# A change to a kernel

A Trainium2 kernel in raw Bass. Each change is traced through the code before it is run; then its result is given, and at the end why.

## The inputs

From the reference program:

~~~python
kernel_name = 'mk_lm_tower_d1_tok_ids768_r4_bb73b2'
~~~

The reference program's inputs, by name, type and shape:

~~~text
x: int32 [64, 128]
L0_tok_emb: float32 [50257, 192]
L0_attn_W_qkv: float32 [192, 4608]
L0_attn_b_qkv: float32 [4608]
L0_attn_W_proj: float32 [1536, 192]
L0_attn_b_proj: float32 [192]
L0_ffn_switch_w: float32 [192, 8]
L0_ffn_switch_b: float32 [8]
L0_ffn_w1: float32 [8, 192, 768]
L0_ffn_b1: float32 [8, 768]
L0_ffn_w2: float32 [8, 768, 192]
L0_ffn_b2: float32 [8, 192]
~~~

## The kernel

This version passes the check below. Parts that the changes do not touch are left out, as marked.

~~~python
from contextlib import ExitStack
import concourse.bass as bass
from concourse import mybir
ALU = mybir.AluOpType
ACT = mybir.ActivationFunctionType
AX = mybir.AxisListType
F32 = mybir.dt.float32
F16 = mybir.dt.float16
BF16 = mybir.dt.bfloat16
I32 = mybir.dt.int32
U16 = mybir.dt.uint16
U8 = mybir.dt.uint8
P = 128
B, T = 64, 128
N = B * T
D = 192
HEADS = 8
HD = HEADS * D
DH = D // 2
GT = T // HEADS
G = N // GT
TG = G // P
CG = P // GT
UNIT = 2
CU = P // UNIT
CHUNKS = (G + 1 + CG - 1) // CG
E = 8
F = 768
FC = F // P
# ... lines 30 to 32 left out
MU = MS * CG
FILLS = 8
# ... lines 35 to 41 stand in the diff
BYTES = BIG + 2
PAY = BYTES + 2 * T
def build(nc, x, emb, w_qkv, b_qkv, w_proj, b_proj, sw, sb_, w1, b1, w2, b2, out):
    ctx = ExitStack()
    with ctx:
        def sb(name, shape, dt=F32):
            return ctx.enter_context(nc.sbuf_tensor(name, shape, dt))
# ... lines 49 to 56 stand in the diff
        AREA = 2 * 3 * HD
        area = sb("area", [P, AREA])
        wqkv_s = area[0:DH + 1, :].rearrange("p (h n) -> p h n", h=2)
# ... lines 60 to 62 left out
        w1_s = sb("w1_s", [DH + 1, 2, E, F])
        w2_s = sb("w2_s", [P, FC, E, D])
        b2_s = sb("b2_s", [E, D])
        WORK = 8192
        work = sb("work", [P, WORK])
        ident = sb("ident", [P, P])
        ident_h = sb("ident_h", [P, P], F16)
# ... lines 70 to 75 stand in the diff
        iota_rb = sb("iota_rb", [P, P], F16)
        iota_1h = sb("iota_1h", [P, P], F16)
        iota_f = sb("iota_f", [P, P])
# ... lines 79 to 127 left out
        mult = sb("mult", [P, 1])
        cur = sb("cur", [P, NCOL])
        cols = sb("cols", [P, CHUNKS + 1, NCOL])
        zl = sb("zl", [P, 1])
        zl_row = sb("zl_row", [GT, P])
        emb_t = sb("emb_t", [P, D])
# ... lines 134 to 147 stand in the diff
        zero0 = sb("zero0", [P, D + 2])
        bz = zero0[:, 0:D]
# ... lines 150 to 153 left out
        banks = [ctx.enter_context(nc.psum_tensor(f"bank{i}", [P, 512], F32)) for i in range(8)]
        mm = banks[0:4]
        ps_s = banks[4:6]
        ps_t = banks[6]
        ps_m = banks[7]
        ps_y = ps_m[:, 0:D]
        ps_x = ps_m[:, D:D + P]
# ... lines 161 to 166 stand in the diff
        ps_from = ps_s[1][:, 0:FROM]
        ps_zl = ps_m[:, 0:1]
        ps_zrow = ps_m[0:GT, 8:8 + P]
# ... lines 170 to 174 left out
        used = [0]
        def cut(base, n):
            a = used[0]
            used[0] += n
            assert used[0] <= base.shape[1]
            return base[:, a:a + n]
# ... lines 181 to 184 left out
        used[0] = 0
# ... lines 186 to 190 left out
        vp = cut(work, CG * D).rearrange("p (g v) -> p g v", g=CG)
        ex = cut(work, CG * P).rearrange("p (g l) -> p g l", g=CG)
        pt = at_k[:, 0:CG * P].rearrange("p (g l) -> p g l", g=CG)
# ... lines 194 to 202 stand in the diff
        tied = cut(area, P // 2).bitcast(F16)
# ... lines 204 to 210 stand in the diff
        kept = cut(area, GT)
        z_out = cut(area, GT)
        v_h = cut(area, 1).bitcast(F16)[:, 0:1]
        sc = cut(area, 24)
        si = cut(area, 4).bitcast(I32)
        acc3 = cut(area, 3)
        add3 = cut(area, 3)
        slot_i = cut(area, 1).bitcast(I32)
# ... lines 219 to 224 stand in the diff
        s_small_in = sem("s_small_in")
        s_w1_in = sem("s_w1_in")
        s_w2_in = sem("s_w2_in")
# ... lines 228 to 267 left out
        s_lmax = sem("s_lmax")
        s_lexp = sem("s_lexp")
        s_bx = sem("s_bx")
        s_bx_out = sem("s_bx_out")
        s_z0_mm = sem("s_z0_mm")
        s_bz = sem("s_bz")
        s_fill_out = sem("s_fill_out")
        s_cur = sem("s_cur")
# ... lines 276 to 282 stand in the diff
        s_acc3_mm = sem("s_acc3_mm")
# ... lines 284 to 290 stand in the diff
        s_cz_mm = sem("s_cz_mm")
        s_yo_mm = sem("s_yo_mm")
# ... lines 293 to 299 left out
        s_pool_steps = sem("s_pool_steps")
        block = ctx.enter_context(nc.Block())
# ... lines 302 to 311 stand in the diff
            sp.dma_start(x_i[B:2 * B, :], x).then_inc(s_x_in, 16)
            sp.dma_start(wqkv_s[0:DH, 0, :], w_qkv[0:DH, :]).then_inc(s_wqkv_in, 16)
            sp.dma_start(wqkv_s[0:DH, 1, :], w_qkv[DH:D, :]).then_inc(s_wqkv_in, 16)
# ... lines 315 to 321 stand in the diff
            sp.wait_ge(s_counts, 1)
            n = sp.value_load(counts_i[0:1, 0:1], min_val=1, max_val=CHUNKS)
# ... lines 324 to 345 stand in the diff
        @block.gpsimd
        def _(pool):
            def iota(out_, pattern, base, mult_):
                return pool.iota(out_, pattern, base=base, channel_multiplier=mult_, allow_small_or_imprecise_dtypes=True)
            iota(row_i[:, 0:1], [[0, 1]], 0, 1)
            pool.memset(c128[:, :], 128.0)
            pool.drain().then_inc(s_rows_set, 1)
            iota(ibase[0:B, :], [[1, B]], 1, 0)
            iota(ibase[B:2 * B, :], [[1, B]], 1 + B, 0)
            pool.drain()
# ... lines 356 to 358 left out
            pool.drain()
            pool.memset(reset_g[:, :, 0:1], 0.0)
            pool.affine_select(out=ident_h[:, :], in_=ident_h[:, :], compare_op=ALU.not_equal, fill=1.0, base=0,
                               pattern=[[-1, P]], channel_multiplier=1)
            pool.drain()
            for h in range(2):
                pool.affine_select(out=before_h[B * h:B * (h + 1), :].rearrange("p (h b) -> p h b", h=2),
                                   in_=ones_h[B * h:B * (h + 1), :].rearrange("p (h b) -> p h b", h=2),
                                   compare_op=ALU.is_gt, fill=0.0, base=-h, pattern=[[1, 2], [2, B]], channel_multiplier=-2)
                iota(gid_h[B * h:B * (h + 1), :], [[1, TG]], 1 + TG * h, 2 * TG)
            pool.drain()
            pool.drain().then_inc(s_order, 1)
# ... lines 371 to 373 left out
            iota(iota_ru[:, :], [[1, CU], [0, UNIT]], 1, 0)
            iota(iota_rb[:, :], [[CG, CG], [0, GT]], 1, 0)
# ... lines 376 to 381 stand in the diff
            pool.memset(zero0[:, :], 0.0)
            pool.memset(cz[:, :], 0.0)
            pool.drain()
            pool.memset(halfm[0:CU, :], -2.0)
            pool.memset(halfm[CU:P, :], -1.0)
            pool.drain()
# ... lines 388 to 392 left out
            pool.drain()
            pool.memset(xt[DH:DH + 1, 0, :], 1.0)
            pool.memset(xft[DH:DH + 1, 0, :], 1.0)
            pool.drain()
# ... lines 397 to 399 left out
            pool.affine_select(out=ident[:, :], in_=ident[:, :], compare_op=ALU.not_equal, fill=1.0, base=0,
                               pattern=[[-1, P]], channel_multiplier=1)
            pool.affine_select(out=lead_h[:, :].rearrange("p (h u) -> p h u", h=2), in_=lead_h[:, :].rearrange("p (h u) -> p h u", h=2),
                               compare_op=ALU.not_equal, fill=1.0, base=0, pattern=[[0, 2], [-UNIT, CU]], channel_multiplier=1)
            pool.drain().then_inc(s_consts, 1)
# ... lines 405 to 410 left out
            for k in range(1, MS):
# ... lines 412 to 414 left out
                pool.drain()
            pool.tensor_scalar(slot_of[:, 2:3], slot_of[:, 1:2], -float(CG), None, ALU.mult)
            pool.drain()
            pool.tensor_tensor(slot_of[:, 3:4], slot_of[:, 0:1], slot_of[:, 2:3], ALU.add)
            pool.drain()
            pool.tensor_scalar(units[:, :, :], unit_of[:, :, :], slot_of[:, 3:4], None, ALU.is_equal)
            pool.tensor_scalar(others[:, :, :], others[:, :, :], slot_of[:, 1:2], -1e30, ALU.is_equal, ALU.mult)
            pool.drain()
            pool.tensor_scalar(unit_of[:, :, :], units[:, :, :], -1.0, 1.0, ALU.mult, ALU.add)
            pool.drain()
            pool.tensor_tensor(others[:, :, :], others[:, :, :],
                               unit_of[:, :, :].rearrange("p (o j) k -> p o (j k)", o=1).to_broadcast([MU, MS, P]), ALU.mult)
            pool.drain().then_inc(s_mask, 1)
            def deviation(s, count):
                pool.wait_ge(s_var, count)
                pool.sem_inc(s_pool_steps, 1)
                pool.tensor_scalar(s[:, 9:10], s[:, 7:8], EPS, None, ALU.add)
                pool.drain()
# ... lines 433 to 435 left out
            with pool.Fori(0, n) as c:
                pool.wait_ge(s_id, c + 1)
                pool.sem_inc(s_pool_steps, 1)
# ... lines 439 to 445 stand in the diff
                pool.sem_inc(s_pool_steps, 1)
                pool.wait_ge(s_fill_out, 16 * FILLS)
                pool.indirect_dma_start(out_halves, bass.IndirectOffsetOnAxis(ap=slot_i[:, 0:1], axis=0), yo, None,
# ... lines 449 to 457 left out
            pool.sem_inc(s_pool_steps, 1)
# ... lines 459 to 461 left out
        def _(se):
            se.dma_start(bproj_s[:, :], b_proj.rearrange("(o n) -> o n", o=1)).then_inc(s_small_in, 16)
            se.dma_start(wsw_s[0:DH, :, :], sw.rearrange("(h p) e -> p h e", h=2)).then_inc(s_small_in, 16)
            se.dma_start(wsw_s[DH:DH + 1, 0, :], sb_.rearrange("(o n) -> o n", o=1)).then_inc(s_small_in, 16)
            se.dma_start(wproj_s[:, :, :], w_proj.rearrange("(j p) d -> p j d", p=DH)).then_inc(s_wproj_in, 16)
            se.dma_start(w1_s[0:DH, 0, :, :], w1[:, 0:DH, :].rearrange("e p f -> p e f")).then_inc(s_w1_in, 16)
            x_bytes = x_i.bitcast(U8).rearrange("p (t k) -> p t k", k=4)
            se.wait_ge(s_x_in, 32)
            for t in range(TG):
                se.activation(pay[:, t, BYTES:BYTES + T], x_bytes[:, :, 1], ACT.Copy, scale=256.0)
                last = se.copy(pay[:, t, BYTES + T:PAY], x_bytes[:, :, 0])
# ... lines 473 to 475 left out
            with se.Fori(0, n) as c:
# ... lines 477 to 482 left out
                se.wait_ge(s_act_tiles, c * 9 + 12)
                se.dma_start(v_d, vn).then_inc(s_v_stored, 16)
                for i in range(4):
                    k = 3 + 2 * i
                    se.wait_ge(s_tile_mm, c * 15 + k + 1)
                    se.copy(qt[:, i % 2, :, 4 * (i // 2):4 * (i // 2) + 4, :].rearrange("p g j r -> p j g r"),
                            mm[k % 4][0:DH, :].rearrange("p (j g r) -> p j g r", j=4, g=CG)).then_inc(s_act_tiles, 1)
                se.wait_ge(s_v_stored, c * 16 + 16)
# ... lines 491 to 493 left out
                for half in range(2):
                    se.wait_ge(s_max, c * 2 + half + 1)
                    for g in range(4 * half, 4 * half + 4):
                        last = se.activation(ex[:, g, :], ps_s[half][:, P * (g % 4):P * (g % 4 + 1)], ACT.Exp, bias=sm[:, 1, g:g + 1])
                    last.then_inc(s_exp, 1)
                for half in range(2):
                    se.wait_ge(s_pt_mm, c * 2 + half + 1)
                    se.copy(pt[:, 4 * half:4 * half + 4, :].rearrange("p g a -> p (g a)"), ps_t[:, :]).then_inc(s_pt, 1)
                for i in range(2):
                    k = 11 + 2 * i
                    se.wait_ge(s_tile_mm, c * 15 + k + 1)
                    se.copy(ot[:, 0, :, 64 * i:64 * i + 64].rearrange("p j (g r) -> p g j r", r=GT),
# ... lines 506 to 516 stand in the diff
                    se.copy(yo[:, 4 * i * D:(4 * i + 2) * D], mm[2 * i][:, 0:2 * D]).then_inc(s_yo_act, 1)
            se.wait_ge(s_az, n)
            se.copy(zt[:, 10:GT, :], az[:, :].rearrange("p (r d) -> p r d", r=1).to_broadcast([P, GT - 10, D])).then_inc(s_zt_act, 1)
            se.nop()
        @block.tensor
        def _(pe):
# ... lines 523 to 531 left out
            for t in range(TG):
                last = pe.matmul(ps_s[0][:, 0:3], ones_h[:, :], cls[:, :, t], start=t == 0, stop=t == TG - 1)
            last.then_inc(s_rank_mm, 1)
# ... lines 535 to 537 left out
            def run_idle(k):
                for i in range(k):
                    pe.matmul(mm[3][:, :], ones_h[:, :], pay[:, :, :].rearrange("p t k -> p (t k)")[:, 0:512], start=True, stop=True)
# ... lines 541 to 544 left out
            def bank_left(c, k):
                prev = LEFT[k]
                base = 0 if k < 4 else 1
# ... lines 548 to 555 left out
            with pe.Fori(0, n) as c:
                pe.wait_ge(s_pick, c + 1)
                for t in range(TG):
                    pe.matmul(ps_from, pick[:, t, :], pay[:, t, 0:FROM], start=t == 0, stop=t == TG - 1)
                    last = pe.matmul(ps_row, pick[:, t, :], pay[:, t, FROM:PAY], start=t == 0, stop=t == TG - 1)
# ... lines 561 to 564 left out
                for t in range(TG):
                    last = pe.matmul(ps_zrow, gid_h[:, t:t + 1].to_broadcast([P, GT]), pick_z[:, t, :], start=t == 0, stop=t == TG - 1)
# ... lines 567 to 579 left out
                for i in range(8):
# ... lines 581 to 583 left out
                    for j in range(4):
                        a = which * HD + (4 * jb + j) * D + half * DH
                        o_ = mm[k % 4][0:DH, P * j:P * (j + 1)]
                        pe.matmul(o_, wqkv_s[:, 0, a:a + DH], xt[:, 0, :], start=True, stop=False)
                        last = pe.matmul(o_, wqkv_s[0:DH, 1, a:a + DH], xt[0:DH, 1, :], start=False, stop=True)
# ... lines 589 to 594 left out
                for half in range(2):
                    pe.matmul(ps_s[half][:, :], sides[:, half, :], others[:, :, :].rearrange("p s n -> p (s n)"), start=True, stop=False,
                              skip_group_check=True)
                    for g in range(4 * half, 4 * half + 4):
                        o_ = ps_s[half][:, P * (g % 4):P * (g % 4 + 1)]
                        for h in range(2):
                            last = pe.matmul(o_, qt[:, h, g, :, :].rearrange("p j r -> p (j r)"),
# ... lines 602 to 604 left out
                for half in range(2):
                    pe.wait_ge(s_p, c * 2 + half + 1)
                    pe.wait_ge(s_pt, c * 2 + half + 1)
                    for g in range(4 * half, 4 * half + 4):
                        last = pe.transpose(ps_t[:, P * (g % 4):P * (g % 4 + 1)], ex[:, g, :], ident[:, :])
                    last.then_inc(s_pt_mm, 1)
                pe.wait_ge(s_v_moved, c * 128 + 256)
                for i in range(4):
# ... lines 613 to 616 left out
                    for g in range(4 * gq, 4 * gq + 4):
                        last = pe.matmul(mm[k % 4][0:DH, P * (g % 4):P * (g % 4 + 1)],
                                         vp[:, g, half * DH:(half + 1) * DH], pt[:, g, :], start=True, stop=True)
                    last.then_inc(s_tile_mm, 1)
# ... lines 621 to 625 left out
                for j in range(HEADS):
                    for half in range(2):
                        last = pe.matmul(ps_y, ot[:, half, j, :], wproj_s[:, 2 * j + half, :],
                                         start=False, stop=j == HEADS - 1 and half == 1)
                last.then_inc(s_y_mm, 1)
                run_idle(11)
                pe.wait_ge(s_xf, c + 1)
                turn_rows(xf, ps_x, ps_x2).then_inc(s_xft_mm, 1)
# ... lines 634 to 660 stand in the diff
                    r = 2 * i + a
                    last = pe.matmul(mm[i][:, D * a:D * (a + 1)], lhs[:, 2 * r:2 * r + 2, :].rearrange("p h u -> p (h u)"), rhs,
# ... lines 663 to 700 stand in the diff
                for i in range(4):
                    rows_out(i, sel_k, acc, True).then_inc(s_yo_mm, 1)
            pe.nop()
        @block.vector
        def _(dve):
            def then(ins):
                dve.drain()
# ... lines 708 to 794 left out
            with dve.Fori(0, n) as c:
# ... lines 796 to 837 left out
                for i in range(4):
                    k = 4 + 2 * i
                    dve.wait_ge(s_tile_mm, c * 15 + k + 1)
                    dve.tensor_copy(kt[:, i % 2, :, 4 * (i // 2):4 * (i // 2) + 4, :].rearrange("p g j r -> p j g r"),
                                    mm[k % 4][0:DH, :].rearrange("p (j g r) -> p j g r", j=4, g=CG)).then_inc(s_dve_tiles, 1)
                dve.wait_ge(s_mrow_mm, c + 1)
                dve.tensor_copy(mrow[:, :], ps_t[:, 0:P]).then_inc(s_mrow, 1)
# ... lines 845 to 859 left out
                for i in range(2):
                    k = 12 + 2 * i
                    dve.wait_ge(s_tile_mm, c * 15 + k + 1)
                    dve.tensor_copy(ot[:, 1, :, 64 * i:64 * i + 64].rearrange("p j (g r) -> p g j r", r=GT),
# ... lines 864 to 870 stand in the diff
                dve.wait_ge(s_l_mm, c + 1)
                then(dve.tensor_reduce(rt[:, 0:1], ps_l, AX.X, ALU.max))
                dve.tensor_scalar(rt[:, 1:2], rt[:, 0:1], -1.0, None, ALU.mult)
                dve.tensor_scalar(rt[:, 24:32], ps_l, rt[:, 0:1], float(E), ALU.is_lt, ALU.mult).then_inc(s_lmax, 1)
# ... lines 875 to 885 stand in the diff
                dve.sem_inc(s_bz, 1)
            dve.memset(acc3, 0.0)
# ... lines 888 to 911 stand in the diff
                    then(dve.tensor_scalar(tmp_a, gb, src[:, 2:3], None, ALU.is_gt))
                    then(dve.scalar_tensor_tensor(out=tmp_a, in0=pb, scalar=src[:, 0:1], in1=tmp_a, op0=ALU.is_equal, op1=ALU.mult))
                    then(dve.scalar_tensor_tensor(out=tmp_a, in0=pb, scalar=src[:, 0:1], in1=tmp_a, op0=ALU.is_lt, op1=ALU.add))
# ... lines 915 to 918 left out
                dve.scalar_tensor_tensor(out=tied, in0=rb, scalar=route, in1=tmp_a, op0=ALU.is_equal, op1=ALU.mult).then_inc(s_ahead, 1)
# ... lines 920 to 924 left out
                dve.tensor_scalar(sc[:, 4:5], p0, prob, many, ALU.is_lt, ALU.mult)
                dve.tensor_tensor(tie_p, tie_p, same, ALU.mult)
                then(dve.scalar_tensor_tensor(out=more, in0=more, scalar=float(GT), in1=over_p, op0=ALU.mult, op1=ALU.add))
# ... lines 928 to 938 stand in the diff
                then(dve.tensor_scalar(room, room, -1.0, float(CAP), ALU.mult, ALU.add))
                then(dve.scalar_tensor_tensor(out=paired(kept), in0=halves(ps_t[:, 0:GT]), scalar=room, in1=halves(zrow), op0=ALU.is_lt, op1=ALU.mult))
# ... lines 941 to 943 left out
                lead_ps = ps_t[:, GT + 1:GT + 2]
                dve.wait_ge(s_moved, (n + j) * 16)
# ... lines 946 to 959 stand in the diff
                dve.tensor_scalar(left, tot3[:, 0:1], -1.0, float(CAP), ALU.mult, ALU.add)
                then(dve.tensor_tensor(both, tot3[:, 1:2], mz[:, :], ALU.add))
                then(dve.tensor_scalar(left, left, 0.0, both, ALU.max, ALU.min))
                then(dve.tensor_tensor(si[:, 0:1], left, tot3[:, 2:3], ALU.subtract))
# ... lines 964 to 970 stand in the diff
                                              accum_out=sc[0:GT, 18:19]))
                dve.tensor_scalar(sc[:, 15:16], sc[:, 13:14], -NOWHERE, NOWHERE, ALU.mult, ALU.add)
                dve.tensor_scalar(sc[0:GT, 16:17], pcol[0:GT, :], part[0:GT, :], None, ALU.is_lt)
                then(dve.tensor_scalar(sc[0:GT, 19:20], sc[0:GT, 18:19], float(GT), pcol[0:GT, :], ALU.mult, ALU.add))
                dve.scalar_tensor_tensor(out=zslot_i, in0=sc[:, 13:14], scalar=sc[:, 14:15], in1=sc[:, 15:16], op0=ALU.mult, op1=ALU.add)
# ... lines 976 to 985 stand in the diff
                dve.drain().then_inc(s_az, 1)
                for i in range(2):
                    dve.wait_ge(s_yo_mm, j * 4 + 2 * i + 2)
                    dve.tensor_copy(yo[:, (4 * i + 2) * D:(4 * i + 4) * D], mm[2 * i + 1][:, 0:2 * D]).then_inc(s_yo_dve, 1)
                then(dve.tensor_copy(cur[:, :], cols[:, bass.ds(j + 1, 1), :].rearrange("p o k -> p (o k)")))
                dve.sem_inc(s_cur, 1)
            dve.tensor_copy(zt[:, 0:10, :], az[:, :].rearrange("p (r d) -> p r d", r=1).to_broadcast([P, 10, D])).then_inc(s_zt_dve, 1)
# ... lines 993 to 1009 left out
~~~

## The check

Each version is built for the chip and then run in the instruction-level simulator with its race detector on. The run must end, and the outputs must be finite and agree with the reference within bounds. A version can fail by a data race, a semaphore race, a deadlock, NaN or inf, wrong values, a read of memory that it has not written, or a refusal by the build. The simulator fills memory that was never written with NaN and refuses most reads of bytes that still belong to an earlier tile.

## Change 1, to the kernel above

~~~diff
--- before.py
+++ after.py
@@ -35,7 +35,10 @@
 EPS = 1e-5
 NOWHERE = 65536.0
 PAD = 65535
-NCOL = 24
+NCOL = 28
+TILE = 32
+SLOTS = 12 * TILE
+SPARE = 3
 GID, RANKZ, KIND = GT, GT + 1, GT + 2
 FROM = GT + 4
 BIG = FROM + GT
@@ -49,8 +52,7 @@
         def sem(name):
             return ctx.enter_context(nc.semaphore(name))
         v_d = nc.dram_tensor("v_d", (P, HD), F32, kind="Internal").ap()
-        bx_d = nc.dram_tensor("bx_d", (CHUNKS * P, 2 * D), F32, kind="Internal").ap()
-        xft_d = nc.dram_tensor("xft_d", (CHUNKS * DH, 2 * P), F32, kind="Internal").ap()
+        bx_d = nc.dram_tensor("bx_d", (CHUNKS * P, 2 * D + 1), F32, kind="Internal").ap()
         out_rows = out.rearrange("b t d -> (b t) d")
         out_halves = out.rearrange("b (g r) d -> (b g) (r d)", r=HALF)
         out_groups = out.rearrange("b (g r) d -> (b g) (r d)", r=GT)
@@ -70,6 +72,9 @@
         ones = sb("ones", [P, P])
         ones_h = sb("ones_h", [P, P], F16)
         before_h = sb("before_h", [P, P], F16)
+        lower_h = sb("lower_h", [P, P], F16)
+        iota_s = sb("iota_s", [P, SLOTS], F16)
+        pcol3 = sb("pcol3", [P, 3])
         first = sb("first", [P, P])
         lead_h = sb("lead_h", [P, P], F16)
         iota_ru = sb("iota_ru", [P, P], F16)
@@ -134,14 +139,20 @@
         h_cur = sb("h_cur", [P, D])
         h1 = sb("h1", [P, D])
         xn = sb("xn", [P, D])
-        bx = sb("bx", [P, 2 * D + 2])
+        bx = sb("bx", [P, 2 * D + 3])
         xf = bx[:, 0:D]
-        bm = bx[:, D:2 * D]
+        bm = bx[:, D + 1:2 * D + 1]
+        bx_p = bx[:, 2 * D + 1:2 * D + 2]
+        bx_r = bx[:, 2 * D + 2:2 * D + 3]
         xt = sb("xt", [DH + 1, 2, P])
         xft = sb("xft", [DH + 1, 2, P])
         st = sb("st", [P, 12])
         st2 = sb("st2", [P, 12])
         rt = sb("rt", [P, 40])
+        onehot = sb("onehot", [P, E], F16)
+        spill = sb("spill", [P, 4, E])
+        place_s = sb("place_s", [P, 6])
+        extra_i = sb("extra_i", [1, SPARE], I32)
         sm = sb("sm", [P, 4, CG])
         mrow = sb("mrow", [P, P])
         mdiag = sb("mdiag", [P, P])
@@ -161,6 +172,10 @@
         ps_x2 = ps_m[:, D + P:D + 2 * P]
         ps_l = ps_m[:, D + 2 * P:D + 2 * P + E]
         ps_z0 = ps_m[:, 0:D + 2]
+        ps_cum = ps_m[:, D + 16:D + 16 + E]
+        ps_cnt = ps_m[:, D + 16 + E:D + 16 + 2 * E]
+        ps_o = ps_m[:, 0:D]
+        ps_acc = ps_s[0][:, 0:D]
         ps_rank = ps_m[:, 0:3 * TG]
         ps_tot = ps_m[:, 32:35]
         ps_row = ps_t[:, 0:PAY - FROM]
@@ -194,9 +209,14 @@
         ot = at_q[0:DH, :].rearrange("p (h j t) -> p h j t", h=2, j=HEADS)
         used[0] = 0
         hg = cut(area, 2 * F).rearrange("p (a f) -> p a f", a=2)
+        ht = cut(area, F).rearrange("p (f s) -> p f s", f=FC)
+        xs = cut(area, 2 * SLOTS)[0:DH + 1, :].rearrange("p (h s) -> p h s", h=2)
+        perm = cut(area, SLOTS)
+        back = cut(area, 3 * P).rearrange("p (g t) -> p g t", g=3)
+        o_sb = cut(area, 3 * D).rearrange("p (g d) -> p g d", g=3)
+        xp = cut(area, D)
         acc = cut(area, D)
         yo = cut(area, HALF * D)
-        zt = cut(area, GT * D).rearrange("p (r d) -> p r d", r=GT)
         sel_b = cut(area, GT * CU).rearrange("p (s u) -> p s u", s=GT)
         sel_k = cut(area, GT * CU).rearrange("p (s u) -> p s u", s=GT)
         ahead = cut(area, P // 2).bitcast(F16)
@@ -204,7 +224,6 @@
         tmp_a = cut(area, P)
         tmp_b = cut(area, P)
         src = cut(area, 8)
-        w8 = cut(area, E)
         turned_e = cut(area, P)[0:E, :]
         zexc = cut(area, GT // 2).bitcast(F16)
         zinc = cut(area, GT)
@@ -219,6 +238,10 @@
         zslot_i = cut(area, 1).bitcast(I32)
         bslot_i = cut(area, 1).bitcast(I32)
         zsel = cut(area, P)[0:GT, :]
+        used[0] = 0
+        w1_x = cut(work, SPARE * 2 * F)[0:DH + 1, :].rearrange("p (t h f) -> p t h f", t=SPARE, h=2)
+        w2_x = cut(work, SPARE * FC * D).rearrange("p (t f d) -> p t f d", t=SPARE, f=FC)
+        zt = work[:, 0:GT * D].rearrange("p (r d) -> p r d", r=GT)
         s_x_in = sem("s_x_in")
         s_wqkv_in = sem("s_wqkv_in")
         s_wproj_in = sem("s_wproj_in")
@@ -276,7 +299,23 @@
         s_cur_in = sem("s_cur_in")
         s_turn_mm = sem("s_turn_mm")
         s_onehot = sem("s_onehot")
-        s_b2_mm = sem("s_b2_mm")
+        s_route = sem("s_route")
+        s_cnt_mm = sem("s_cnt_mm")
+        s_perm = sem("s_perm")
+        s_extra = sem("s_extra")
+        s_xs_mm = sem("s_xs_mm")
+        s_xs_act = sem("s_xs_act")
+        s_xs_dve = sem("s_xs_dve")
+        s_back = sem("s_back")
+        s_w1_x = sem("s_w1_x")
+        s_w2_x = sem("s_w2_x")
+        s_ht_mm = sem("s_ht_mm")
+        s_ht_act = sem("s_ht_act")
+        s_ht_dve = sem("s_ht_dve")
+        s_o_act = sem("s_o_act")
+        s_o_dve = sem("s_o_dve")
+        s_acc_mm = sem("s_acc_mm")
+        s_act_steps = sem("s_act_steps")
         s_ahead = sem("s_ahead")
         s_ahead_mm = sem("s_ahead_mm")
         s_acc3 = sem("s_acc3")
@@ -284,7 +323,6 @@
         s_h_mm = sem("s_h_mm")
         s_hg = sem("s_hg")
         s_o_mm = sem("s_o_mm")
-        s_o_read = sem("s_o_read")
         s_sel_b = sem("s_sel_b")
         s_sel_k = sem("s_sel_k")
         s_c = sem("s_c")
@@ -302,10 +340,9 @@
         @block.sync
         def _(sp):
             sp.sem_inc(s_v_moved, 128)
-            sp.sem_inc(s_bx_out, 32)
+            sp.sem_inc(s_bx_out, 16)
             sp.sem_inc(s_pt, 1)
-            sp.sem_inc(s_cur_in, 32)
-            sp.sem_inc(s_o_read, 2)
+            sp.sem_inc(s_cur_in, 16)
             sp.sem_inc(s_yo_act, 2)
             sp.sem_inc(s_yo_dve, 2)
             sp.dma_start(x_i[0:B, :], x).then_inc(s_x_in, 16)
@@ -315,7 +352,8 @@
             sp.dma_start(wqkv_s[DH:DH + 1, 0, :], b_qkv.rearrange("(o n) -> o n", o=1)).then_inc(s_wqkv_in, 16)
             sp.wait_ge(s_moved, 16)
             sp.dma_start(w1_s[0:DH, 1, :, :], w1[:, DH:D, :].rearrange("e p f -> p e f")).then_inc(s_w1_in, 16)
-            sp.dma_start(w1_s[DH:DH + 1, 0, :, :], b1.rearrange("(o e) f -> o e f", o=1)).then_inc(s_w1_in, 16)
+            for h in range(2):
+                sp.dma_start(w1_s[DH:DH + 1, h, :, :], b1.rearrange("(o e) f -> o e f", o=1)).then_inc(s_w1_in, 16)
             sp.dma_start(b2_s[:, :], b2).then_inc(s_w2_in, 16)
             for f in range(FC):
                 sp.dma_start(w2_s[:, f, :, :], w2.rearrange("e (c p) d -> c p e d", p=P)[f]).then_inc(s_w2_in, 16)
@@ -324,22 +362,20 @@
             with sp.Fori(0, n) as c:
                 sp.wait_ge(s_bx, c + 1)
                 sp.sem_inc(s_sp_steps, 1)
-                sp.dma_start(bx_d[bass.ds(c * P, P), :], bx[:, 0:2 * D]).then_inc(s_bx_out, 16)
-                sp.dma_start(xft_d[bass.ds(c * DH, DH), :], xft[0:DH, :, :].rearrange("p h t -> p (h t)")).then_inc(s_bx_out, 16)
+                sp.dma_start(bx_d[bass.ds(c * P, P), :], bx[:, 0:2 * D + 1]).then_inc(s_bx_out, 16)
             sp.wait_ge(s_bz, n)
             sp.sem_inc(s_sp_steps, 1)
             for i in range(FILLS):
                 rows = N // FILLS
                 sp.dma_start(out_rows[i * rows:(i + 1) * rows, :].rearrange("(p r) d -> p r d", p=P),
                              bz.rearrange("p (r d) -> p r d", r=1).to_broadcast([P, rows // P, D])).then_inc(s_fill_out, 16)
-            sp.wait_ge(s_bx_out, n * 32 + 32)
+            sp.wait_ge(s_bx_out, n * 16 + 16)
             sp.sem_inc(s_sp_steps, 1)
             with sp.Fori(0, n) as j:
                 sp.wait_ge(s_yo_mm, j * 4 + 4)
                 sp.sem_inc(s_sp_steps, 1)
-                sp.dma_start(bx[:, 0:2 * D], bx_d[bass.ds(j * P, P), :]).then_inc(s_cur_in, 16)
-                sp.dma_start(xft[0:DH, :, :].rearrange("p h t -> p (h t)"), xft_d[bass.ds(j * DH, DH), :]).then_inc(s_cur_in, 16)
-            sp.wait_ge(s_cur_in, n * 32 + 32)
+                sp.dma_start(bx[:, 0:2 * D + 1], bx_d[bass.ds(j * P, P), :]).then_inc(s_cur_in, 16)
+            sp.wait_ge(s_cur_in, n * 16 + 16)
             sp.sem_inc(s_sp_steps, 1)
             sp.wait_ge(s_fill_out, 16 * FILLS)
             sp.nop()
@@ -376,6 +412,11 @@
             iota(iota_1h[:, :], [[1, P]], 1, 0)
             iota(iota_c[:, :, :], [[0, 2], [1, T]], 1, 0)
             iota(iota_f[:, :], [[1, P]], 0, 0)
+            iota(iota_s[:, :], [[1, SLOTS]], 0, 0)
+            iota(pcol3[:, :], [[P, 3]], 0, 1)
+            pool.memset(bx[:, D:D + 1], 1.0)
+            pool.affine_select(out=lower_h[:, :], in_=ones_h[:, :], compare_op=ALU.is_gt, fill=0.0, base=0,
+                               pattern=[[1, P]], channel_multiplier=-1)
             iota(pcol[:, :], [[0, 1]], 0, 1)
             pool.memset(m16[:, :], 0.0)
             pool.memset(flags[:, :], 0.0)
@@ -439,7 +480,14 @@
                 pool.indirect_dma_start(emb_t[:, :], None, emb, bass.IndirectOffsetOnAxis(ap=idi[:, 0:1], axis=0)).then_inc(s_moved, 16)
                 deviation(st, c * 2 + 1)
                 deviation(st2, c * 2 + 2)
+            pool.wait_ge(s_w2_in, 16 * (FC + 1))
             with pool.Fori(0, n) as j:
+                pool.wait_ge(s_extra, j + 1)
+                pool.sem_inc(s_pool_steps, 1)
+                for t in range(SPARE):
+                    e = pool.value_load(extra_i[0:1, t:t + 1], min_val=0, max_val=E - 1)
+                    last = pool.tensor_copy(w2_x[:, t, :, :], w2_s[:, :, bass.ds(e, 1), :].rearrange("p f e d -> p f (e d)"))
+                last.then_inc(s_w2_x, 1)
                 pool.wait_ge(s_yo_act, j * 2 + 4)
                 pool.sem_inc(s_pool_steps, 1)
                 pool.wait_ge(s_yo_dve, j * 2 + 4)
@@ -506,11 +554,37 @@
                             mm[k % 4][0:DH, :].rearrange("p (g j r) -> p g j r", g=4, j=HEADS)).then_inc(s_act_tiles, 1)
                 se.wait_ge(s_lmax, c + 1)
                 se.activation(rt[:, 8:16], ps_l, ACT.Exp, bias=rt[:, 1:2], accum_out=rt[:, 2:3]).then_inc(s_lexp, 1)
+            def spare_first(t):
+                e = se.value_load(extra_i[0:1, t:t + 1], min_val=0, max_val=E - 1)
+                return se.copy(w1_x[:, t, :, :], w1_s[:, :, bass.ds(e, 1), :].rearrange("p h e f -> p h (e f)"))
+            def gelu(j, g):
+                for i in range(2):
+                    se.wait_ge(s_h_mm, j * 6 + 2 * g + i + 1)
+                    se.activation(hg[:, g % 2, 384 * i:384 * (i + 1)], mm[2 * (g % 2) + i][:, 0:384], ACT.Gelu).then_inc(s_hg, 1)
+            def hidden_turned(j, g, parts):
+                for i in range(parts):
+                    se.wait_ge(s_ht_mm, j * 6 + 2 * g + i + 1)
+                    se.copy(ht[:, 3 * i:3 * i + 3, :].rearrange("p f s -> p (f s)"), ps_s[i][:, 0:384]).then_inc(s_ht_act, 1)
+            def out_stored(j, g):
+                se.wait_ge(s_o_mm, j * 3 + g + 1)
+                se.copy(o_sb[:, g, :], ps_o).then_inc(s_o_act, 1)
+            se.wait_ge(s_w1_in, 64)
             with se.Fori(0, n) as j:
-                for e in range(E):
-                    for i in range(2):
-                        se.wait_ge(s_h_mm, j * 16 + 2 * e + i + 1)
-                        se.activation(hg[:, e % 2, 384 * i:384 * (i + 1)], mm[2 * (e % 2) + i][:, 0:384], ACT.Gelu).then_inc(s_hg, 1)
+                se.wait_ge(s_xs_mm, j + 1)
+                se.copy(xs[0:DH, 0, :], ps_s[0][0:DH, 0:SLOTS]).then_inc(s_xs_act, 1)
+                se.wait_ge(s_extra, j + 1)
+                se.sem_inc(s_act_steps, 1)
+                for t in range(SPARE - 1):
+                    spare_first(t)
+                gelu(j, 0)
+                spare_first(SPARE - 1).then_inc(s_w1_x, 1)
+                hidden_turned(j, 0, 2)
+                gelu(j, 1)
+                gelu(j, 2)
+                out_stored(j, 0)
+                hidden_turned(j, 1, 2)
+                out_stored(j, 1)
+                hidden_turned(j, 2, 1)
                 se.wait_ge(s_moved, (n + j) * 16)
                 for i in range(2):
                     se.wait_ge(s_yo_mm, j * 4 + 2 * i + 1)
@@ -634,27 +708,43 @@
                 pe.wait_ge(s_xft, c + 1)
                 pe.matmul(ps_l, xft[:, 0, :], wsw_s[:, 0, :], start=True, stop=False)
                 pe.matmul(ps_l, xft[0:DH, 1, :], wsw_s[0:DH, 1, :], start=False, stop=True).then_inc(s_l_mm, 1)
+                run_idle(5)
+                pe.wait_ge(s_route, c + 1)
+                pe.matmul(ps_cum, lower_h[:, :], onehot[:, :], start=True, stop=True)
+                pe.matmul(ps_cnt, ones_h[:, :], onehot[:, :], start=True, stop=True).then_inc(s_cnt_mm, 1)
+                pe.wait_ge(s_bx, c + 1)
+                pe.matmul(ps_z0, first[:, :], bx[:, D + 1:2 * D + 3], start=True, stop=True).then_inc(s_z0_mm, 1)
                 run_idle(8)
-                pe.wait_ge(s_bx, c + 1)
-                pe.matmul(ps_z0, first[:, :], bx[:, D:2 * D + 2], start=True, stop=True).then_inc(s_z0_mm, 1)
-            pe.wait_ge(s_w1_in, 48)
+            pe.wait_ge(s_w1_in, 64)
             pe.wait_ge(s_w2_in, 16 * (FC + 1))
-            def hidden(j, e):
+            def first_of(g, t, h, i):
+                k_ = DH + h
+                fs = slice(384 * i, 384 * (i + 1))
+                return w1_s[0:k_, h, 4 * g + t, fs] if g < 2 else w1_x[0:k_, t, h, fs]
+            def second_of(g, t, f):
+                return w2_s[:, f, 4 * g + t, :] if g < 2 else w2_x[:, t, f, :]
+            def tiles(g):
+                return 4 if g < 2 else SPARE
+            def hidden(g):
                 for i in range(2):
-                    if e > 1:
-                        pe.wait_ge(s_hg, j * 16 + 2 * (e - 2) + i + 1)
-                    bank = mm[2 * (e % 2) + i]
+                    bank = mm[2 * (g % 2) + i]
+                    for h in range(2):
+                        for t in range(tiles(g)):
+                            a = P * g + TILE * t
+                            last = pe.matmul(bank[TILE * t:TILE * (t + 1), 0:384], xs[0:DH + h, h, a:a + TILE], first_of(g, t, h, i),
+                                             start=h == 0, stop=h == 1)
+                    last.then_inc(s_h_mm, 1)
+            def turn_hidden(j, g):
+                for i in range(2):
+                    pe.wait_ge(s_hg, j * 6 + 2 * g + i + 1)
                     for f in range(3):
-                        fs = slice(P * (3 * i + f), P * (3 * i + f + 1))
-                        o_ = bank[:, P * f:P * (f + 1)]
-                        pe.matmul(o_, w1_s[:, 0, e, fs], xft[:, 0, :], start=True, stop=False)
-                        last = pe.matmul(o_, w1_s[0:DH, 1, e, fs], xft[0:DH, 1, :], start=False, stop=True)
-                    last.then_inc(s_h_mm, 1)
-            def expert_out(j, e):
-                pe.wait_ge(s_hg, j * 16 + 2 * e + 2)
-                pe.wait_ge(s_o_read, j * 8 + e + 1)
+                        last = pe.transpose(ps_s[i][:, P * f:P * (f + 1)], hg[:, g % 2, P * (3 * i + f):P * (3 * i + f + 1)], ident[:, :])
+                    last.then_inc(s_ht_mm, 1)
+            def expert_out(g):
                 for f in range(FC):
-                    last = pe.matmul(ps_s[e % 2][:, 0:D], hg[:, e % 2, P * f:P * (f + 1)], w2_s[:, f, e, :], start=f == 0, stop=f == FC - 1)
+                    for t in range(tiles(g)):
+                        last = pe.matmul(ps_o[TILE * t:TILE * (t + 1), :], ht[:, f, TILE * t:TILE * (t + 1)], second_of(g, t, f),
+                                         start=f == 0, stop=f == FC - 1)
                 last.then_inc(s_o_mm, 1)
             def rows_out(i, lhs, rhs, opened):
                 for a in range(2):
@@ -663,38 +753,51 @@
                                      start=not opened and a == 0, stop=opened, skip_group_check=True)
                 return last
             with pe.Fori(0, n) as j:
-                pe.wait_ge(s_cur_in, j * 32 + 32)
+                pe.wait_ge(s_cur_in, j * 16 + 16)
                 pe.wait_ge(s_yo_act, j * 2 + 2)
                 pe.wait_ge(s_yo_dve, j * 2 + 2)
-                hidden(j, 0)
+                pe.wait_ge(s_perm, j + 1)
+                pe.matmul(ps_s[0][0:DH, 0:SLOTS], bx[:, 0:DH], perm, start=True, stop=True)
+                pe.matmul(ps_s[1][0:DH + 1, 0:SLOTS], bx[:, DH:D + 1], perm, start=True, stop=True).then_inc(s_xs_mm, 1)
                 pe.wait_ge(s_cur, j + 1)
-                for i in range(3):
-                    last = pe.transpose(ps_t[:, P * i:P * (i + 1)], cur[:, i:i + 1].to_broadcast([P, P]), ident[:, :])
+                for i, k in enumerate((0, 1, 2, 24)):
+                    last = pe.transpose(ps_t[:, P * i:P * (i + 1)], cur[:, k:k + 1].to_broadcast([P, P]), ident[:, :])
                 last.then_inc(s_turn_mm, 1)
-                hidden(j, 1)
-                pe.wait_ge(s_onehot, j + 1)
-                pe.matmul(ps_m[:, 0:D], turned_e[:, :], b2_s[:, :], start=True, stop=True).then_inc(s_b2_mm, 1)
-                expert_out(j, 0)
-                hidden(j, 2)
+                pe.wait_ge(s_xs_act, j + 1)
+                pe.wait_ge(s_xs_dve, j + 1)
+                hidden(0)
+                hidden(1)
+                turn_hidden(j, 0)
+                pe.wait_ge(s_w1_x, j + 1)
+                hidden(2)
+                pe.wait_ge(s_ht_act, j * 5 + 2)
+                expert_out(0)
                 pe.wait_ge(s_ahead, j + 1)
                 pe.matmul(ps_t[:, 0:GT], tied[:, :], zexc[:, :], start=True, stop=True)
                 pe.matmul(ps_t[:, GT:GT + 1], ahead[:, :], ones_h[:, 0:1], start=True, stop=True)
                 pe.matmul(ps_t[:, GT + 1:GT + 2], lead_h[:, :], v_h[:, :], start=True, stop=True).then_inc(s_ahead_mm, 1)
-                expert_out(j, 1)
-                hidden(j, 3)
+                turn_hidden(j, 1)
+                pe.wait_ge(s_ht_act, j * 5 + 4)
+                pe.wait_ge(s_o_act, j * 2 + 1)
+                expert_out(1)
                 pe.wait_ge(s_acc3, j + 1)
                 pe.matmul(ps_t[:, GT + 2:GT + 5], ones[:, :], acc3, start=True, stop=True).then_inc(s_acc3_mm, 1)
-                expert_out(j, 2)
-                for e in range(4, E):
-                    hidden(j, e)
-                    expert_out(j, e - 1)
+                turn_hidden(j, 2)
                 pe.wait_ge(s_sel_b, j + 1)
-                pe.wait_ge(s_hg, j * 16 + 14)
-                rows_out(0, sel_b, bm, False)
-                rows_out(1, sel_b, bm, False)
-                expert_out(j, E - 1)
-                rows_out(2, sel_b, bm, False)
-                rows_out(3, sel_b, bm, False)
+                for i in range(4):
+                    rows_out(i, sel_b, bm, False)
+                pe.wait_ge(s_w2_x, j + 1)
+                pe.wait_ge(s_ht_act, j * 5 + 5)
+                pe.wait_ge(s_ht_dve, j + 1)
+                pe.wait_ge(s_o_act, j * 2 + 2)
+                expert_out(2)
+                pe.wait_ge(s_onehot, j + 1)
+                pe.wait_ge(s_back, j + 1)
+                pe.matmul(ps_acc, turned_e[:, :], b2_s[:, :], start=True, stop=False)
+                pe.matmul(ps_acc, back[:, 0, :], o_sb[:, 0, :], start=False, stop=False)
+                pe.matmul(ps_acc, back[:, 1, :], o_sb[:, 1, :], start=False, stop=False)
+                pe.wait_ge(s_o_dve, j + 1)
+                pe.matmul(ps_acc, back[:, 2, :], o_sb[:, 2, :], start=False, stop=True).then_inc(s_acc_mm, 1)
                 pe.wait_ge(s_c, j + 1)
                 pe.wait_ge(s_sel_k, j + 1)
                 pe.matmul(ps_m[:, 256:256 + D], first[:, :], acc, start=True, stop=True).then_inc(s_cz_mm, 1)
@@ -864,7 +967,7 @@
                                     mm[k % 4][0:DH, :].rearrange("p (g j r) -> p g j r", g=4, j=HEADS)).then_inc(s_dve_tiles, 1)
                 dve.wait_ge(s_y_mm, c + 1)
                 then(dve.tensor_tensor(h1[:, :], h_cur[:, :], ps_y, ALU.add))
-                dve.wait_ge(s_bx_out, c * 32 + 32)
+                dve.wait_ge(s_bx_out, c * 16 + 16)
                 norm(xf, h1[:, :], st2, c * 2 + 2).then_inc(s_xf, 1)
                 dve.wait_ge(s_xft_mm, c + 1)
                 turned(xft).then_inc(s_xft, 1)
@@ -875,11 +978,31 @@
                 dve.drain()
                 then(dve.tensor_tensor(rt[:, 24:32], rt[:, 24:32], iota_f[:, 0:E], ALU.add))
                 then(dve.tensor_reduce(cur[:, 1:2], rt[:, 24:32], AX.X, ALU.min))
-                dve.tensor_copy(bx[:, 2 * D + 1:2 * D + 2], cur[:, 1:2])
+                dve.tensor_scalar(onehot[:, :], iota_f[:, 0:E], cur[:, 1:2], None, ALU.is_equal).then_inc(s_route, 1)
+                dve.tensor_copy(bx_r, cur[:, 1:2])
                 dve.wait_ge(s_lexp, c + 1)
                 then(dve.reciprocal(cur[:, 0:1], rt[:, 2:3]))
-                dve.tensor_copy(bx[:, 2 * D:2 * D + 1], cur[:, 0:1])
+                dve.tensor_copy(bx_p, cur[:, 0:1])
                 dve.scalar_tensor_tensor(out=bm, in0=xf, scalar=cur[:, 0:1], in1=h1[:, :], op0=ALU.mult, op1=ALU.add).then_inc(s_bx, 1)
+                base, spare_base, at_s, jump, shift, offs_s = (place_s[:, k:k + 1] for k in range(6))
+                more_t, upto, below, part_s = (spill[:, k, :] for k in range(4))
+                dve.tensor_scalar(base, cur[:, 1:2], float(TILE), None, ALU.mult)
+                dve.tensor_scalar(spare_base, cur[:, 1:2], -float(TILE), float(TILE * (E - 1)), ALU.mult, ALU.add)
+                dve.wait_ge(s_cnt_mm, c + 1)
+                then(dve.tensor_scalar(more_t, ps_cnt, float(TILE), None, ALU.is_gt))
+                then(dve.scalar_tensor_tensor(out=more_t, in0=ps_cnt, scalar=float(2 * TILE), in1=more_t, op0=ALU.is_gt, op1=ALU.add))
+                dve.scalar_tensor_tensor(out=part_s, in0=ps_cum, scalar=1.0, in1=onehot[:, :], op0=ALU.mult, op1=ALU.mult, accum_out=at_s)
+                then(dve.scalar_tensor_tensor(out=more_t, in0=ps_cnt, scalar=float(3 * TILE), in1=more_t, op0=ALU.is_gt, op1=ALU.add))
+                then(dve.tensor_tensor_scan(upto, ones[:, 0:E], more_t, 0.0, ALU.mult, ALU.add))
+                then(dve.tensor_tensor(below, upto, more_t, ALU.subtract))
+                then(dve.scalar_tensor_tensor(out=part_s, in0=below, scalar=float(TILE), in1=onehot[:, :], op0=ALU.mult, op1=ALU.mult, accum_out=jump))
+                then(dve.tensor_tensor(shift, jump, spare_base, ALU.add))
+                then(dve.scalar_tensor_tensor(out=offs_s, in0=at_s, scalar=float(TILE), in1=shift, op0=ALU.is_ge, op1=ALU.mult))
+                then(dve.scalar_tensor_tensor(out=cur[:, 24:25], in0=at_s, scalar=base, in1=offs_s, op0=ALU.add, op1=ALU.add))
+                for t in range(SPARE):
+                    last = dve.scalar_tensor_tensor(out=part_s, in0=upto, scalar=t + 0.5, in1=ones[:, 0:E], op0=ALU.is_lt, op1=ALU.mult,
+                                                    accum_out=cur[:, 25 + t:26 + t])
+                    dve.drain()
                 dve.tensor_copy(cols[:, bass.ds(c + 1, 1), :].rearrange("p o k -> p (o k)"), cur[:, :])
                 dve.wait_ge(s_z0_mm, c + 1)
                 then(dve.scalar_tensor_tensor(out=zero0[:, :], in0=ps_z0, scalar=cur[:, 7:8], in1=zero0[:, :], op0=ALU.mult, op1=ALU.add))
@@ -888,24 +1011,26 @@
             dve.drain().then_inc(s_cur, 1)
             prob, route, gid, many, zb, us, lead = (cur[:, k:k + 1] for k in range(7))
             zrow = cur[:, 8:8 + GT]
-            pb, rb, gb = (ps_t[:, P * i:P * (i + 1)] for i in range(3))
+            pb, rb, gb, sb_t = (ps_t[:, P * i:P * (i + 1)] for i in range(4))
             def paired(a):
                 return a.rearrange("p (r h) -> p h r", h=2)
             def halves(a):
                 return a.rearrange("p (h r) -> p h r", h=2)
-            def add_expert(j, e):
-                dve.drain()
-                dve.wait_ge(s_o_mm, j * 8 + e + 1)
-                return dve.scalar_tensor_tensor(out=acc, in0=ps_s[e % 2][:, 0:D], scalar=w8[:, e:e + 1], in1=acc, op0=ALU.mult, op1=ALU.add)
             with dve.Fori(0, n) as j:
-                dve.tensor_scalar(w8, iota_f[:, 0:E], route, prob, ALU.is_equal, ALU.mult)
+                dve.tensor_scalar(perm, iota_s[:, :], cur[:, 24:25], None, ALU.is_equal).then_inc(s_perm, 1)
+                dve.tensor_scalar(extra_i[:, :], cur[0:1, 25:25 + SPARE], float(E - 1), None, ALU.min).then_inc(s_extra, 1)
                 dve.tensor_copy(v_h, lead)
                 dve.tensor_copy(paired(z_out), halves(zrow))
                 dve.memset(ahead, 0.0)
                 then(dve.tensor_tensor_scan(zinc, over(ones[:, 0:1], [GT]), zrow, 0.0, ALU.mult, ALU.add))
                 dve.tensor_tensor(zexc, zinc, zrow, ALU.subtract)
+                dve.wait_ge(s_xs_mm, j + 1)
+                dve.tensor_copy(xs[:, 1, :], ps_s[1][0:DH + 1, 0:SLOTS]).then_inc(s_xs_dve, 1)
                 dve.wait_ge(s_turn_mm, j + 1)
                 dve.tensor_scalar(turned_e, rb[0:E, :], pcol[0:E, :], None, ALU.is_equal).then_inc(s_onehot, 1)
+                for g in range(3):
+                    last = dve.tensor_scalar(back[:, g, :], sb_t, pcol3[:, g:g + 1], None, ALU.is_equal)
+                last.then_inc(s_back, 1)
                 dve.drain()
                 with dve.Fori(0, n) as c:
                     then(dve.tensor_copy(src, cols[:, bass.ds(c + 1, 1), 0:8].rearrange("p o k -> p (o k)")))
@@ -928,11 +1053,8 @@
                 dve.tensor_tensor(more, more, same, ALU.mult)
                 dve.tensor_tensor(add3[:, 0:1], sc[:, 4:5], same, ALU.mult)
                 dve.tensor_tensor(add3[:, 1:2], tie_p, many, ALU.mult)
-                dve.wait_ge(s_cur_in, j * 32 + 32)
-                dve.wait_ge(s_b2_mm, j + 1)
-                then(dve.tensor_tensor(acc, ps_m[:, 0:D], xf, ALU.subtract))
-                dve.tensor_scalar(acc, acc, prob, None, ALU.mult)
-                add_expert(j, 0).then_inc(s_o_read, 1)
+                dve.wait_ge(s_cur_in, j * 16 + 16)
+                dve.tensor_scalar(xp, xf, prob, None, ALU.mult)
                 dve.wait_ge(s_ahead_mm, j + 1)
                 room = sc[:, 5:6]
                 then(dve.tensor_tensor(room, ps_t[:, GT:GT + 1], more, ALU.add))
@@ -946,14 +1068,11 @@
                 dve.tensor_scalar(sc[:, 7:8], lead_ps, 0.0, NOWHERE, ALU.is_equal, ALU.mult)
                 then(dve.tensor_scalar(sc[:, 8:9], lead_ps, 2.0, halfm[:, :], ALU.mult, ALU.add))
                 dve.tensor_tensor(slot_i, sc[:, 7:8], sc[:, 8:9], ALU.add).then_inc(s_acc3, 1)
-                add_expert(j, 1).then_inc(s_o_read, 1)
                 units_b = iota_f[:, 0:CU].rearrange("p (o u) -> p o u", o=1).to_broadcast([P, GT, CU])
                 dve.scalar_tensor_tensor(out=sel_b, in0=units_b, scalar=us, in1=over(z_out.rearrange("p (s o) -> p s o", o=1), [GT, CU]),
                                          op0=ALU.is_equal, op1=ALU.mult).then_inc(s_sel_b, 1)
-                add_expert(j, 2).then_inc(s_o_read, 1)
                 dve.scalar_tensor_tensor(out=sel_k, in0=units_b, scalar=us, in1=over(kept.rearrange("p (s o) -> p s o", o=1), [GT, CU]),
                                          op0=ALU.is_equal, op1=ALU.mult).then_inc(s_sel_k, 1)
-                add_expert(j, 3).then_inc(s_o_read, 1)
                 dve.wait_ge(s_acc3_mm, j + 1)
                 tot3 = ps_t[:, GT + 2:GT + 5]
                 left, both, whole, part = (sc[:, k:k + 1] for k in (9, 10, 11, 12))
@@ -964,7 +1083,6 @@
                 dve.tensor_scalar(si[:, 1:2], si[:, 0:1], 4, None, ALU.arith_shift_right)
                 then(dve.tensor_scalar(si[:, 2:3], si[:, 0:1], GT - 1, None, ALU.bitwise_and))
                 then(dve.tensor_copy(sc[:, 11:13], si[:, 1:3]))
-                add_expert(j, 4).then_inc(s_o_read, 1)
                 dve.tensor_scalar(sc[:, 13:14], pcol[:, :], whole, None, ALU.is_lt)
                 dve.tensor_scalar(sc[:, 14:15], zl[:, :], -1.0, None, ALU.add)
                 then(dve.scalar_tensor_tensor(out=zsel, in0=iota_f[0:GT, :], scalar=whole[0:GT, :], in1=zl_row[:, :], op0=ALU.is_equal, op1=ALU.mult,
@@ -976,10 +1094,12 @@
                 dve.tensor_scalar(sc[0:GT, 17:18], sc[0:GT, 16:17], -NOWHERE, NOWHERE, ALU.mult, ALU.add)
                 then(dve.tensor_scalar(sc[0:GT, 19:20], sc[0:GT, 19:20], -float(GT), None, ALU.add))
                 dve.scalar_tensor_tensor(out=bslot_i[0:GT, :], in0=sc[0:GT, 16:17], scalar=sc[0:GT, 19:20], in1=sc[0:GT, 17:18], op0=ALU.mult, op1=ALU.add)
-                add_expert(j, 5).then_inc(s_o_read, 1)
-                add_expert(j, 6).then_inc(s_o_read, 1)
-                add_expert(j, 7).then_inc(s_o_read, 1)
-                dve.drain().then_inc(s_c, 1)
+                dve.wait_ge(s_ht_mm, j * 6 + 6)
+                dve.tensor_copy(ht[:, 3:6, :].rearrange("p f s -> p (f s)"), ps_s[1][:, 0:384]).then_inc(s_ht_dve, 1)
+                dve.wait_ge(s_o_mm, j * 3 + 3)
+                dve.tensor_copy(o_sb[:, 2, :], ps_o).then_inc(s_o_dve, 1)
+                dve.wait_ge(s_acc_mm, j + 1)
+                dve.scalar_tensor_tensor(out=acc, in0=ps_acc, scalar=prob, in1=xp, op0=ALU.mult, op1=ALU.subtract).then_inc(s_c, 1)
                 dve.wait_ge(s_cz_mm, j + 1)
                 then(dve.scalar_tensor_tensor(out=cz[:, :], in0=ps_m[:, 256:256 + D], scalar=cur[:, 7:8], in1=cz[:, :], op0=ALU.mult, op1=ALU.add))
                 dve.tensor_tensor(az[:, :], cz[:, :], bz, ALU.add)
~~~

### Trace

1. The diff, in order.
- NCOL becomes 28. TILE=32, SLOTS=384, SPARE=3.
- `bx_d` gets 2D+1 columns; `xft_d` goes.
- New SBUF: `lower_h`, `iota_s`, `pcol3`, `onehot`, `spill`, `place_s`, `extra_i`. `bx` gains a ones column at D.
- New PSUM views: `ps_cum` (bank7, 208:216), `ps_cnt` (bank7, 216:224), `ps_o` (bank7, 0:192), `ps_acc` (bank4).
- `area` is recut. `w1_x`, `w2_x` and `zt` lie on `work`.
- Semaphores for routing, turning and output replace `s_b2_mm` and `s_o_read`.
- sync: one DMA per chunk each way, `b1` loaded twice. gpsimd: constants and `w2_x` copies. scalar: `xs`, `w1_x`, gelu, `ht`, `o_sb`. tensor: count matmuls, slot-packed experts. vector: placement, `perm`, `back`, new `acc`.

2. Space. The printed `area` cuts come to: hg 1536, ht 768, xs 768, perm 384, back 384, o_sb 576, xp 192, acc 192, yo 1536 (taking HALF=8), sel_b and sel_k 2048, giving 8384 words. The later printed cuts add about 742, giving roughly 9126 of 9216. `work` takes 4608+3456=8064 of 8192, and `zt` needs 3072. Both fit; HALF and a few cuts are unprinted.

3. Is each DMA count right? `s_w1_in` has one increment from scalar, one for the upper half and two for `b1`: 64, matching both waits. `s_bx_out` is preset to 16, so at c=0 the wait is 16, at c=1 it is 32, and at the end n*16+16. `s_cur_in` follows the same arithmetic: j=0 passes on the preset and uses the last chunk still in `bx`; j=1 waits 32, after the load of chunk 0. The load itself waits `s_yo_mm, j*4+4`, which is after `xp`, `perm` and the b-row readers.

4. Placement values. For rank at_s<32 the slot is 32e+at. For at_s>=32 the shift is 32*below+224-32e, so the slot is at+224+32*below; rank 32 with below=0 gives 256. A chunk of 128 rows on one expert has counts above 32, 64 and 96, so three spare tiles suffice. `cur[:, 25+t]` counts prefixes below t+0.5, which names the owner of spare t, and the min with 7 bounds unused ones. The fp16 iota reaches 383, exact. The placement chain has drains between its dependent operations. Values hold.

5. Shapes and initialised bytes. `xs` half 1 comes from `bx[:, DH:D + 1]`, 97 columns, written to 97 partitions; half 0 is read only on 0:96. The bias row of half 1 therefore meets `w1_s[96,1]`, which the second `b1` DMA wrote. In group 2, three tiles fill partitions 0..95 of mm[0] and mm[1]; 96..127 keep group 0's values, so gelu over all 128 reads written bytes. `ps_o` 96..127 keeps group 1's finite rows, and no slot of 352 or more is selected. Each output quadrant opens its own group, so the zero regions stay separate.

6. Can the packed pipeline lock up? For j=0: PE does xs, scalar and vector copy it, PE does hidden(0), hidden(1), then turn_hidden(0) needs `s_hg` 2. Scalar needs `s_extra` 1, gives gelu(0), then `s_w1_x`. PE does hidden(2) and waits `s_ht_act` 2. Scalar supplies that, then gelu(1), gelu(2), and stores output 0 after `s_o_mm` 1. PE turns group 1, waits `s_ht_act` 4 and `s_o_act` 1, both reachable. `s_acc3` and `s_sel_b` come from vector before its wait for `s_ht_mm` 6. Last come `s_ht_act` 5, `s_ht_dve` 1, `s_o_act` 2, `s_o_dve` 1 and `s_acc_mm` 1. For j=1 all advance by 5, 6, 2 or 1 consistently. No cycle appears.

7. Reuse in the second loop. mm[0] is overwritten by hidden(2) only after `s_hg` reached 2. `hg` slot 0 is overwritten by gelu(2) only after hidden(2)'s semaphore, and TensorE matmuls complete in program order, so the group 0 transposes are past. `ht` is rewritten after the next turning, likewise behind `expert_out`. `ps_s[0]` takes `ps_acc` after `s_ht_act` 5. Each is closed by its wait. `zt` is written after `s_az` n, itself behind `s_acc_mm`, so `w1_x` is finished with.

8. What shares bank 7 in the first loop? PE issues
`pe.wait_ge(s_route, c + 1)` then `pe.matmul(ps_cum, ...)` and `pe.matmul(ps_cnt, ...)`.
Scalar issues `se.activation(rt[:, 8:16], ps_l, ACT.Exp, ...)` after `s_lmax`, signalling `s_lexp`. Vector raises `s_route` on `onehot` before `dve.wait_ge(s_lexp, c + 1)`. So `s_route` says nothing about the Exp. `ps_l` is bank7 448:456, `ps_cum` bank7 208:216, both on all partitions. The columns are disjoint, yet the Exp read and the PE write are unordered in one bank. In the old code PE next touched bank 7 only after `s_bx`, which followed `s_lexp`.

9. A second pair in the same bank is tighter. Vector attaches `s_bx` to the `bm` instruction, then runs `base` and `spare_base`, waits `s_cnt_mm`, and reads `ps_cnt` three times and `ps_cum` once. PE, once `s_bx` is c+1, immediately issues `pe.matmul(ps_z0, first[:, :], bx[:, D + 1:2 * D + 3], ...)`, which writes bank7 0:194. Vector's only later wait, `s_z0_mm`, stands after all four reads. PE has no wait on those reads. For c=0: `s_bx` 1 releases PE while vector has only two [P,1] operations before its first `ps_cnt` read. A 194-column matmul can easily overlap that; middle and last trips are identical.

10. Do disjoint columns excuse it? The Trainium skill, "PSUM — Partial Sum Buffer", says two engines in the same bank and 32-partition quadrant collide even at different addresses, and requires semaphores by bank and quadrant. All four quadrants are shared here. The run_idle(5) matmuls precede the `s_route` wait, and run_idle(8) follows `ps_z0`; neither orders the pairs.

11. Forecast. Arithmetic, counts and liveness hold on the printed lines. The fault met first is bank 7 in chunk c=0: the Exp read against `ps_cum` is possible, and the `ps_cnt` reads against the `ps_z0` write are unordered and near certain to overlap. A PSUM bank conflict should be reported before any output is compared. The remaining doubt is how the detector treats disjoint columns.

Verdict before the run: it fails with a data race (chance of passing: 23 in 100).

### Result

The version failed with a data race.

~~~text
PsumBankConflict: PSUM bank conflict (core 0): PE WRITE(bank7) and the earlier Activation READ(bank7) both use PSUM bank 7, partitions 0-31, and nothing orders them: the earlier instruction is Activation instruction #43 and engine PE is only synchronized with Activation instructions through #42.
Prior Instruction I-478 : ACT Activation wait:S[s_lmax]>=R[Activation_tmp_391] out=[dt.float32@rt_set+8:[[40, 128], [1, 8]], dt.float32@rt_set+2:[[40, 128], [1, 1]]] in=[dt.float32@bank7_set+448:[[512, 128], [1, 8]], dt.float32@rt_set+1:[[40, 128], [1, 1]], 1, 0] func=ActivationFunctionType.Exp  update:S[s_lexp]++1
Current Instruction I-932 :  PE Matmult wait:S[s_route]>=R[PE_tmp_639] out=[dt.float32@bank7_set+208:[[512, 128], [1, 8]]] in=[dt.float16@onehot_set:[[8, 128], [1, 8]], dt.float16@lower_h_set:[[128, 128], [1, 128]]] start_tensor_calc=True stop_tensor_calc=True tile_size=(128, 128) tile_position=(0, 0) 
~~~

## Trying a fix

Step 8 found this fault: the message's I-478 is the Exp reading bank 7 from 448, I-932 the `ps_cum` matmul writing from 208, released only by `s_route`. TensorE must also await `s_lexp`; `s_bx` must follow the count reads, which mends step 9's pair.

~~~diff
--- before.py
+++ after.py
@@ -710,4 +710,5 @@
                 pe.matmul(ps_l, xft[0:DH, 1, :], wsw_s[0:DH, 1, :], start=False, stop=True).then_inc(s_l_mm, 1)
                 run_idle(5)
+                pe.wait_ge(s_lexp, c + 1)
                 pe.wait_ge(s_route, c + 1)
                 pe.matmul(ps_cum, lower_h[:, :], onehot[:, :], start=True, stop=True)
@@ -984,5 +985,5 @@
                 then(dve.reciprocal(cur[:, 0:1], rt[:, 2:3]))
                 dve.tensor_copy(bx_p, cur[:, 0:1])
-                dve.scalar_tensor_tensor(out=bm, in0=xf, scalar=cur[:, 0:1], in1=h1[:, :], op0=ALU.mult, op1=ALU.add).then_inc(s_bx, 1)
+                dve.scalar_tensor_tensor(out=bm, in0=xf, scalar=cur[:, 0:1], in1=h1[:, :], op0=ALU.mult, op1=ALU.add)
                 base, spare_base, at_s, jump, shift, offs_s = (place_s[:, k:k + 1] for k in range(6))
                 more_t, upto, below, part_s = (spill[:, k, :] for k in range(4))
@@ -994,4 +995,5 @@
                 dve.scalar_tensor_tensor(out=part_s, in0=ps_cum, scalar=1.0, in1=onehot[:, :], op0=ALU.mult, op1=ALU.mult, accum_out=at_s)
                 then(dve.scalar_tensor_tensor(out=more_t, in0=ps_cnt, scalar=float(3 * TILE), in1=more_t, op0=ALU.is_gt, op1=ALU.add))
+                dve.drain().then_inc(s_bx, 1)
                 then(dve.tensor_tensor_scan(upto, ones[:, 0:E], more_t, 0.0, ALU.mult, ALU.add))
                 then(dve.tensor_tensor(below, upto, more_t, ALU.subtract))
~~~

The Exp now precedes both count matmuls, and the drain carrying `s_bx` follows `bm` and every read of `ps_cum` and `ps_cnt`, so `ps_z0` is ordered behind them. Each semaphore still advances once per chunk. The count matmuls do not need `s_bx`, so no cycle forms. Bank handovers in the second loop also appear closed. The remaining risk is a fault in left-out lines or in values. Chance of passing: 77 in 100.

The patched version failed with a data race.

~~~text
RaceCondition: Single-core race (core 0)
READ(area) without proper synchronization with prior op WRITE(area) which is DVE instruction #185, but this READ is only synchronized with DVE instructions through #184.
Prior Instruction I-1559 : DVE TensorTensor out=[dt.float32@area_set+8964:[[9216, 128], [1, 1]]] in=[dt.float32@area_set+8964:[[9216, 128], [1, 1]], dt.float32@area_set+8961:[[9216, 128], [1, 1]]] op=AluOpType.mult 
Current Instruction I-1569 : DVE TensorTensor wait:S[s_ahead_mm]>=R[DVE_tmp_1508] out=[dt.float32@area_set+8966:[[9216, 128], [1, 1]]] in=[dt.float32@bank6_set+16:[[512, 128], [1, 1]], dt.float32@area_set+8964:[[9216, 128], [1, 1]]] op=AluOpType.add 
~~~

### A second try, on top of the first

The run shows the first fault gone: the bank conflict is not reported, and another race that it hid appears in the second loop. I-1559 is `dve.tensor_tensor(more, more, same, ALU.mult)`, writing area 8964. I-1569 is the `room` addition, reading that word as `more`. Between them stand the two `add3` products, the `xp` product and waits on other engines, none of which completes #185 first. Before change 1, `then(dve.tensor_tensor(acc, ...))` and the drain in `add_expert(j, 0)` stood there; the change removed both. A drain must separate the pair. Wrapping `xp` in `then` restores one and also completes `add3` and `xp` before their readers. The other removed `add_expert` calls were recounted: `sel_b`, `sel_k`, `left` and the `sc` chain read words already behind remaining `then` drains, so they need none.

~~~diff
--- before.py
+++ after.py
@@ -1057,5 +1057,5 @@
                 dve.tensor_tensor(add3[:, 1:2], tie_p, many, ALU.mult)
                 dve.wait_ge(s_cur_in, j * 16 + 16)
-                dve.tensor_scalar(xp, xf, prob, None, ALU.mult)
+                then(dve.tensor_scalar(xp, xf, prob, None, ALU.mult))
                 dve.wait_ge(s_ahead_mm, j + 1)
                 room = sc[:, 5:6]
~~~

The drain stands after the write of `more` and before `room`, so the reported read is ordered behind instruction #185. It waits only on earlier vector work, changes no count and takes no space, so it cannot close a cycle. The printed dependents of the other removed drains are already separated. What remains is later code in the second loop that this run may not have reached, its left-out lines, and the final values. Chance of passing: 80 in 100.

The patched version passed the check.

The passing run confirms both orders and the added drain; no run tested the moved `s_bx` alone, and the version was not run on a chip. The patch cures both faults and keeps the change. It orders one thing more than the bank needs: the `bx_d` store, which never touches bank 7, now waits for the count reads too.

## Why change 1 failed

Two engines in one PSUM bank and quadrant need an order even at disjoint columns, as the message and the PSUM skill page have it. Before the change, PE's next write to bank 7 was `ps_z0`, behind `s_bx`, whose instruction follows the `s_lexp` wait. A chip would be harmed whenever the two overlap: the skill page gives PSUM_COLLISION, status 1004 and mostly wrong read data.

The second run shows a fault of another kind. A vector instruction that reads what an earlier vector instruction wrote needs its completion, and program order alone does not give it. The check states that rule, and the Vector engine page of the Trainium skill says that the automatic flush between operations does not make such a read safe. The page measured stale reads between two consecutive instructions and none with one operation between, so with three products between here it does not show that a chip would go wrong.

The trace in hindsight. The forecast was right. Step 8 decided it, and the result settles step 11's doubt: disjoint columns do not excuse the pair.

One detail is false. Step 6 says that all counts advance by 5, 6, 2 or 1 per trip, but `s_o_mm`, which it uses, advances by 3 (`j * 3 + g + 1`); the waits match that count, so its conclusion is not harmed. Step 11's "near certain to overlap" for the `ps_z0` write against the `ps_cnt` reads is a guess about timing, and no run reported that pair. That the order is missing can be read from the code, and the patched version supplies it. Step 2 leaned on an unprinted HALF.

The trace missed the second fault. Step 4 checked drains in the placement chain only, and no step checked those that left with `add_expert` and the old `acc` line. The second run shows that the first of these places needed one.

To carry over. When a new matmul writes a column range of a PSUM bank already in use, list every other engine's reads and writes of that bank in the 32-partition quadrants that the matmul touches, at any column, and check that waits order each of them before or after the matmul. A signal issued before the producer's own wait on a reader proves nothing about that reader. When a change deletes instructions, also list the drains that go with them and recheck each same-engine read that stood behind one.
